# A change to a kernel

A Trainium2 kernel in Tile for eight cores. Each change is traced through the code before it is run; then its result is given, and at the end why.

## The inputs

From the reference program:

~~~python
kernel_name = 'mk_vit_tower_cls_d1_tok_img512_r4_51b2c3'
~~~

The reference program's inputs, by name, type and shape, before any split over the cores:

~~~text
x: bfloat16 [64, 3, 96, 96]
cls_tok: bfloat16 [1, 1, 128]
L0_tok_w: bfloat16 [128, 768]
L0_tok_b: bfloat16 [128]
L0_attn_Wq: bfloat16 [128, 128]
L0_attn_Wk: bfloat16 [128, 128]
L0_attn_Wv: bfloat16 [128, 128]
L0_attn_Wb: bfloat16 [8, 128]
L0_attn_mixing: bfloat16 [8, 128]
L0_attn_Wd: bfloat16 [128, 128]
L0_attn_bd: bfloat16 [128]
L0_ffn_g1: bfloat16 [128, 8]
L0_ffn_g2: bfloat16 [8, 128, 8]
L0_ffn_W1: bfloat16 [8, 8, 128, 256]
L0_ffn_b1: bfloat16 [8, 8, 256]
L0_ffn_W2: bfloat16 [8, 8, 256, 128]
L0_ffn_b2: bfloat16 [8, 8, 128]
~~~

## The kernel

This version passes the check below.

~~~python
import numpy as np
import concourse.bass as bass
import concourse.tile as tile
import ml_dtypes
from concourse import mybir
from concourse.dve_ops import TENSOR_MUL_SAT
from concourse.kernels.custom_comms.mesh import tile_mesh_allgather_device
BF = mybir.dt.bfloat16
F32 = mybir.dt.float32
F16 = mybir.dt.float16
I32 = mybir.dt.int32
ENG = mybir.EngineType
ALU = mybir.AluOpType
ACTF = mybir.ActivationFunctionType
X = mybir.AxisListType.X
L = 37
NB = 8
T = NB * L
TP = 100
NT = 3
NTOK = TP * NT
BIG = 3.0e38
ND = 1
LAG = 3
SB = 16.0
def input_shard_spec():
    return {"x": (("core_a", "core_b", "hbm"), None, None, None)}
def kernel(tc: tile.TileContext, ins: dict, outs: list) -> None:
    nc = tc.nc
    out = outs[0]
    x = ins["x"]
    consts = np.zeros((128, 128), np.float32)
    consts[:, :128] = np.eye(128)
    ind = np.zeros((2, NTOK), np.float32)
    for t in range(T):
        ind[1 if t % L == 0 else 0, t] = 1.0
    consts_d = nc.inline_tensor(consts.astype(ml_dtypes.bfloat16), name="consts_tab")
    uc = np.ones((128, 3 * TP), np.float32)
    uc[:TP, :TP] = np.triu(np.ones((TP, TP)), 1) - 1000.0 * np.eye(TP)
    io = np.zeros((128, 304), np.float32)
    io[:, 0:300] = np.arange(300)[None, :] - 1000.0
    for t in range(NT):
        io[:, 300 + t] = np.arange(128) + 128 * t - 1000.0
    uc_d = nc.inline_tensor(uc.astype(ml_dtypes.bfloat16), name="uc_tab")
    io_d = nc.inline_tensor(io.astype(np.float16), name="io_tab")
    ind_d = nc.inline_tensor(ind.astype(ml_dtypes.bfloat16), name="ind_tab")
    from contextlib import ExitStack
    with ExitStack() as es:
        wp = es.enter_context(tc.sbuf_pool(name="wp", bufs=1))
        front = ExitStack()
        dp = es.enter_context(tc.tile_pool(name="dp", bufs=1, space=bass.MemoryType.DRAM))
        ph = es.enter_context(tc.psum_pool(name="ph", bufs=1))
        vp = es.enter_context(tc.sbuf_pool(name="vp", bufs=1))
        sp = front.enter_context(tc.sbuf_pool(name="sp", bufs=1))
        pp = front.enter_context(tc.psum_pool(name="pp", bufs=1))
        def bank(shape, dtype, name):
            return pp.tile(shape, dtype, name=name, tag="w", bufs=6)
        xs = sp.tile([96, 3, 768], BF, name="xs")
        xv = x.rearrange("b c (k r) w -> c b k (r w)", r=8)
        tokw = sp.tile([128, 768], BF, name="tokw")
        wqk = sp.tile([128, 2, 128], BF, name="wqk")
        wvd_in = sp.tile([128, 2, 128], BF, name="wvd_in")
        nc.scalar.dma_start(out=tokw[:], in_=ins["L0_tok_w"][:, :])
        for c in range(3):
            eng = (nc.sync, nc.scalar, nc.sync)[c]
            for b0 in range(0, 8, 8):
                eng.dma_start(out=xs[:, c, :], in_=xv[c])
        idb = wp.tile([128, 128], BF, name="idb")
        nc.gpsimd.dma_start(out=idb[:], in_=consts_d[:, :])
        bw = sp.tile([64, 2, 256], BF, name="bw")
        nc.gpsimd.dma_start(out=bw[:, 0, :], in_=ins["L0_ffn_b1"].rearrange("g e h -> (g e) h"))
        nc.gpsimd.dma_start(out=bw[:, 1, :], in_=ins["L0_ffn_W1"].rearrange("g e d h -> (g e) d h")[:, 127, :])
        mw = sp.tile([16, 128], BF, name="mw")
        nc.gpsimd.dma_start(out=mw[0:8], in_=ins["L0_attn_mixing"][:, :])
        nc.gpsimd.dma_start(out=mw[8:16], in_=ins["L0_attn_Wb"][:, :])
        indt = sp.tile([2, NTOK], BF, name="indt")
        nc.gpsimd.dma_start(out=indt[:], in_=ind_d[:, :])
        bc2 = sp.tile([2, 128], BF, name="bc2")
        nc.gpsimd.dma_start(out=bc2[0:1], in_=ins["L0_tok_b"][None, :])
        nc.gpsimd.dma_start(out=bc2[1:2], in_=ins["cls_tok"][0])
        nc.sync.dma_start(out=wqk[:, 0, :], in_=ins["L0_attn_Wq"][:, :])
        nc.sync.dma_start(out=wqk[:, 1, :], in_=ins["L0_attn_Wk"][:, :])
        nc.scalar.dma_start(out=wvd_in[:, 0, :], in_=ins["L0_attn_Wv"][:, :])
        nc.scalar.dma_start(out=wvd_in[:, 1, :], in_=ins["L0_attn_Wd"][:, :])
        bd = sp.tile([1, 128], BF, name="bd")
        nc.gpsimd.dma_start(out=bd[:], in_=ins["L0_attn_bd"][None, :])
        gt = wp.tile([128, 72], F32, name="gt")
        nc.gpsimd.dma_start(out=gt[:, 0:8], in_=ins["L0_ffn_g1"][:, :])
        nc.gpsimd.dma_start(out=gt[:, 8:72].rearrange("d (g e) -> d g e", g=8), in_=ins["L0_ffn_g2"].rearrange("g d e -> d g e"))
        b2n = wp.tile([64, 128], BF, name="b2n")
        nc.gpsimd.dma_start(out=b2n[:], in_=ins["L0_ffn_b2"].rearrange("g e h -> (g e) h"))
        uct = wp.tile([128, 3 * TP], BF, name="uct")
        nc.gpsimd.dma_start(out=uct[:], in_=uc_d[:, :])
        iot = wp.tile([128, 304], F16, name="iot")
        nc.gpsimd.dma_start(out=iot[:], in_=io_d[:, :])
        w1s, w2s = [], []
        for g in range(8):
            w1s.append(wp.tile([128, 8, 256], BF, name=f"w1_{g}"))
            w2s.append(wp.tile([128, 8, 2, 128], BF, name=f"w2_{g}"))
        nc.scalar.preload_act_table_set("natural_log_exp_and_others")
        ones = sp.tile([1, 128], BF, name="ones")
        nc.vector.memset(ones[:], 1.0)
        epst = sp.tile([128, 1], F32, name="epst")
        nc.vector.memset(epst[:], 1e-5)
        pT = sp.tile([128, 6, 3 * 128], BF, name="pT")
        nc.vector.memset(pT[:, :, 0:T].rearrange("p k (b l) -> p k b l", l=L)[:, :, :, 0], 0.0)
        nc.vector.memset(pT[:, :, T:], 0.0)
        onesE = sp.tile([128, 2, 2, 16], BF, name="onesE")
        nc.vector.memset(onesE[:], 0.0)
        nc.vector.memset(onesE[:, 0, 0, :], 1.0)
        nc.vector.memset(onesE[:, 1, 1, :], 1.0)
        xnT = sp.tile([128, 7 * L + 64 + 1], BF, name="xnT")
        nc.vector.memset(xnT[:, NTOK:], 0.0)
        AT = sp.tile([128, NB * 8 * L + 4], BF, name="AT")
        nc.vector.memset(AT[:, NB * 8 * L:], 0.0)
        ctxT = sp.tile([128, NTOK], BF, name="ctxT")
        nc.vector.memset(ctxT[:, T:], 0.0)
        vm = sp.tile([128, 2, 4, 4, 2, 16], BF, name="vm")
        nc.vector.memset(vm[:], 0.0)
        mine = wp.tile([128, NT, 128], BF, name="mine")
        nc.vector.memset(mine[:], 0.0)
        for g in range(2):
            nc.gpsimd.memset(w1s[g][:, 0, 0:1], 0.0)
        vrow = sp.tile([64, 256], BF, name="vrow")
        vra = sp.tile([64, 256], F32, name="vra")
        nc.gpsimd.tensor_scalar(vra[:], bw[:, 0, :], 1.0 / SB, None, op0=ALU.mult)
        nc.gpsimd.tensor_tensor(vrow[:], vra[:], bw[:, 1, :], op=ALU.subtract)
        vd = dp.tile([64, 256], BF, name="vd")
        nc.gpsimd.dma_start(out=vd[:], in_=vrow[:])
        for g in range(2, 8):
            nc.gpsimd.tensor_copy(w1s[g][0:64, 0, 0:1], vrow[:, 0:1])
        for g in range(8):
            nc.gpsimd.tensor_copy(w2s[g][0:64, 0, 0, 0:1], vrow[:, 0:1])
        def ztile(shape, dtype, name, val=0.0):
            t = wp.tile(shape, dtype, name=name)
            flat = t[:].rearrange("p " + " ".join("abc"[:len(shape) - 1]) + " -> p (" + " ".join("abc"[:len(shape) - 1]) + ")") if len(shape) > 2 else t[:]
            nc.gpsimd.memset(flat.bitcast(F32) if dtype == BF else flat, val)
            return t
        cg = ztile([128, NT, 192], BF, "cg")
        xb = ztile([128, NT, 128], BF, "xb")
        posP = ztile([128, NT, 8], F32, "posP", 5000.0)
        vbs = {}
        def load1(g):
            nc.sync.dma_start(out=w1s[g][:], in_=ins["L0_ffn_W1"][g].rearrange("e d h -> d e h"))
        def loadv(g):
            vbs[g] = vp.tile([128, 8, 256], BF, name="vb", tag="vb", bufs=3)
            nc.sync.dma_start(out=vbs[g][:], in_=vd[g * 8:(g + 1) * 8, :].partition_broadcast(128))
            nc.gpsimd.tensor_tensor(w1s[g][:], w1s[g][:], vbs[g][:], op=ALU.add)
        def load2(g):
            nc.sync.dma_start(out=w2s[g][:], in_=ins["L0_ffn_W2"][g].rearrange("e (p j) d -> p e j d", j=2))
        load1(0)
        load1(1)
        loadv(0)
        loadv(1)
        XgT = ztile([128, 8, NTOK], BF, "XgT")
        cTs = ztile([128, 8, NTOK], BF, "cTs")
        load1(2)
        load2(0)
        loadv(2)
        Ysb = ztile([128, 8, 384], BF, "Ysb")
        for g in range(3, 8):
            load1(g)
            loadv(g)
            load2(g - 2)
        load2(6)
        load2(7)
        DTb = ztile([128, 3, NT, 328], BF, "DTb")
        idf = sp.tile([128, 128], F32, name="idf")
        nid = sp.tile([100, 100], BF, name="nid")
        nc.vector.tensor_copy(idf[:], idb[:])
        nc.vector.tensor_scalar(nid[:], idb[0:100, 0:100], -1.0, None, op0=ALU.mult)
        pw = bank([128, 6, 128], BF, "pw")
        for k in range(6):
            nc.tensor.transpose(pw[:, k, :], tokw[:, k * 128:(k + 1) * 128], idb[:])
        wT = sp.tile([128, 6, 128], BF, name="wT")
        nc.scalar.copy(wT[:], pw[:])
        xr = sp.tile([96, 3, 6, 8, 16], BF, name="xr")
        for c in range(3):
            nc.vector.tensor_copy(xr[:, c], xs[:, c].rearrange("p (i w j) -> p w i j", i=8, w=6))
            pt = bank([128, 6, 96], BF, f"pt{c}")
            for w in range(6):
                nc.tensor.transpose(pt[:, w, :], xr[:, c, w].rearrange("p i j -> p (i j)"), idb[0:96, 0:96])
            ptv = pt.rearrange("p w (b k s) -> p s b k w", b=8, s=2)
            for s in range(2):
                for bh in range(2):
                    bs = slice(bh * 4, bh * 4 + 4)
                    dst = pT[:, c * 2 + s, bh * 4 * L:(bh * 4 + 4) * L].rearrange("p (b l) -> p b l", l=L)[:, :, 1:37].rearrange("p b (k w) -> p b k w", w=6)
                    if s == 0:
                        nc.vector.tensor_copy(dst, ptv[:, s, bs])
                    else:
                        nc.scalar.copy(dst, ptv[:, s, bs])
        h_ps = ph.tile([128, NT, 128], F32, name="h_ps", tag="h", bufs=1)
        first = True
        for k in range(6):
            for j in range(NT):
                nc.tensor.matmul(h_ps[:, j, :], lhsT=pT[:, k, j:384:NT], rhs=wT[:, k, :], start=first, stop=False, skip_group_check=True)
                first = False
        for j in range(NT):
            nc.tensor.matmul(h_ps[0:TP, j, :], lhsT=indt[:, j::NT], rhs=bc2[:], start=False, stop=True, skip_group_check=True)
        pm = bank([128, 16], BF, "pm")
        nc.tensor.transpose(pm[:], mw[:], idb[0:16, 0:16])
        mwT = sp.tile([128, 16], F32, name="mwT")
        nc.vector.tensor_scalar(mwT[:], pm[:], 0.25, None, op0=ALU.mult)
        wkm = sp.tile([128, 8, 128], BF, name="wkm")
        for h in range(8):
            nc.vector.tensor_scalar(wkm[:, h, :], wqk[:, 1, :], mwT[:, h:h + 1], None, op0=ALU.mult)
        M = sp.tile([128, 8, 128], BF, name="M")
        for i in range(2):
            pM = bank([128, 4, 128], F32, f"pM{i}")
            nc.tensor.matmul(pM[:], lhsT=wqk[:, 0, :], rhs=wkm[:, i * 4:(i + 1) * 4, :], start=True, stop=True)
            nc.scalar.copy(M[:, i * 4:(i + 1) * 4, :], pM[:])
        wvd = sp.tile([128, 2, 128], BF, name="wvd")
        pv = bank([128, 2, 128], BF, "pv")
        nc.tensor.transpose(pv[:, 0, :], wvd_in[:, 0, :], idb[:])
        nc.tensor.transpose(pv[:, 1, :], wvd_in[:, 1, :], idb[:])
        nc.scalar.copy(wvd[:], pv[:])
        def layernorm(outs_, name, mid=None):
            st = sp.tile([TP, NT, 6], F32, name=name + "st")
            mv = sp.tile([TP, NT, 2], F32, name=name + "mv")
            lv = sp.tile([TP, NT], F32, name=name + "lv")
            rs = sp.tile([TP, NT], F32, name=name + "rs")
            for j in range(NT):
                nc.vector.bn_stats(st[:, j, :], h_ps[0:TP, j, :])
                nc.vector.bn_aggr(mv[:, j, :], st[:, j, :])
            nc.scalar.activation(lv[:], mv[:, :, 1], ACTF.Ln, bias=epst[0:TP, :])
            nc.scalar.activation(rs[:], lv[:], ACTF.Exp, scale=-0.5)
            if mid is not None:
                mid()
            for j in range(NT):
                nc.vector.tensor_scalar(outs_[:, j, :], h_ps[0:TP, j, :], mv[:, j, 0:1], rs[:, j:j + 1], op0=ALU.subtract, op1=ALU.mult)
        xn = sp.tile([TP, NT, 128], BF, name="xn")
        layernorm(xn, "l1")
        pxt = bank([128, NT, TP], BF, "pxt")
        for j in range(NT):
            nc.tensor.transpose(pxt[:, j, :], xn[:, j, :], idb[0:TP, 0:TP])
        nc.vector.tensor_copy(xnT[:, 0:NTOK].rearrange("p (t j) -> p j t", j=NT), pxt[:])
        ATv = AT[:, 0:NB * 8 * L].rearrange("p (b h l) -> p b h l", b=NB, h=8)
        for h in range(8):
            pA = bank([128, T], F32, f"pA{h}")
            nc.tensor.matmul(pA[:], lhsT=M[:, h, :], rhs=xnT[:, 0:T], start=True, stop=True)
            pAv = pA.rearrange("p (b l) -> p b l", b=NB)
            if h % 2 == 0:
                nc.vector.tensor_scalar(ATv[:, :, h, :], pAv, mwT[:, 8 + h:9 + h], None, op0=ALU.add)
            else:
                nc.scalar.activation(ATv[:, :, h, :], pAv, ACTF.Identity, bias=mwT[:, 8 + h:9 + h])
        sb127 = sp.tile([128, 1], F32, name="sb127")
        nc.vector.tensor_scalar(sb127[:], idb[:, 127:128], SB, None, op0=ALU.mult)
        for j in range(NT):
            nc.tensor.matmul(h_ps[0:TP, j, :], lhsT=ones[:, 0:TP], rhs=bd[:], start=False, stop=False, skip_group_check=True)
        pvv = bank([128, 4, 128], F32, "pvv")
        for b in range(8):
            o = 64 * (b % 2)
            nc.tensor.matmul(pvv[o:o + 64, b // 2, :], lhsT=xnT[:, b * L:b * L + 64], rhs=wvd[:, 0, :], start=True, stop=True, tile_position=(0, o))
        mxs, PTs = [], []
        pSs, pSTs = [], []
        for i in range(4):
            pS = bank([100, 6, L], F32, f"pS{i}")
            for q in range(6):
                b, ch = 2 * i + q // 3, q % 3
                o = b * 8 * L + ch * 100
                nc.tensor.matmul(pS[:, q, :], lhsT=AT[:, o:o + 100], rhs=xnT[:, b * L:(b + 1) * L], start=True, stop=True)
            mx = sp.tile([100, 6], BF, name=f"mx{i}")
            nc.vector.tensor_reduce(mx[:], pS[:], axis=X, op=ALU.max)
            mxs.append(mx)
        pvw = pvv.rearrange("p i (h two c) -> p i h two c", two=2, c=16)
        nc.scalar.copy(vm[:, 0, :, :, 0, :], pvw[:, :, :, 0, :])
        nc.scalar.copy(vm[:, 1, :, :, 1, :], pvw[:, :, :, 1, :])
        pCD = [pp.tile([128, 2, 4, L], F32, name="pCD0", tag="y", bufs=1), bank([128, 2, 4, L], F32, "pCD1")]
        for i in range(4):
            pST = bank([128, 8 * L], F32, f"pST{i}")
            for u in range(2):
                b, o = 2 * i + u, 64 * u
                nc.tensor.matmul(pST[o:o + 64, :], lhsT=xnT[:, b * L:b * L + 64], rhs=AT[:, b * 8 * L:(b + 1) * 8 * L], start=True, stop=False, tile_position=(0, o), skip_group_check=True)
            for u in range(2):
                o = 64 * u
                for ch in range(3):
                    n = 100 if ch < 2 else 96
                    nc.tensor.matmul(pST[o:o + 64, ch * 100:ch * 100 + n], lhsT=mxs[i][:, u * 3 + ch:u * 3 + ch + 1].to_broadcast([100, 64]), rhs=nid[:, 0:n], start=False, stop=ch == 2, tile_position=(0, o), skip_group_check=True)
            PT = sp.tile([128, 8, L], BF, name=f"PT{i}")
            nc.scalar.activation(PT[:], pST.rearrange("p (h l) -> p h l", h=8), ACTF.Exp)
            PTs.append(PT)
        for i in range(4):
            for which in (1, 0):
                for hq in range(4):
                    for par in range(2):
                        for u in range(2):
                            o = 64 * u
                            lt = (vm[o:o + L, par, i, hq] if which == 0 else onesE[o:o + L, par]).rearrange("p a c -> p (a c)")
                            nc.tensor.matmul(pCD[u][32 * hq:32 * hq + 32, which, i, :], lhsT=lt, rhs=PTs[i][o:o + L, 2 * hq + par, :],
                                             start=par == 0, stop=par == 1, tile_position=(o, 32 * hq), skip_group_check=True)
        ctv = ctxT[:, 0:T].rearrange("p (i u l) -> p u i l", u=2, l=L)
        for u in range(2):
            rD = sp.tile([128, 4, L], F32, name=f"rD{u}")
            lD = sp.tile([128, 4, L], F32, name=f"lD{u}")
            nc.scalar.activation(lD[:], pCD[u][:, 1], ACTF.Ln)
            nc.scalar.activation(rD[:], lD[:], ACTF.Exp, scale=-1.0)
            nc.vector.tensor_tensor(ctv[:, u], pCD[u][:, 0], rD[:], op=ALU.mult)
        for j in range(NT):
            nc.tensor.matmul(h_ps[0:TP, j, :], lhsT=ctxT[:, j:NTOK:NT], rhs=wvd[:, 1, :], start=False, stop=True, skip_group_check=True)
        xf = sp.tile([TP, NT, 128], F32, name="xf")
        layernorm(xf, "l2")
        pxf = bank([128, NT, TP], F32, "pxf")
        for j in range(NT):
            nc.tensor.transpose(pxf[:, j, :], xf[:, j, :], idf[0:TP, 0:TP])
        xfT = sp.tile([128, NTOK], F32, name="xfT")
        nc.vector.tensor_copy(xfT[:], pxf.rearrange("p j t -> p (j t)"))
        xbT = wp.tile([128, NTOK], BF, name="xbT")
        nc.scalar.activation(xbT[:], pxf.rearrange("p j t -> p (j t)"), ACTF.Identity, bias=sb127[:])
        nc.scalar.copy(xb[0:TP], xf[:])
        nc.vector.tensor_scalar(xb[0:TP, :, 127], xf[:, :, 127], SB, None, op0=ALU.add)
        pl = bank([TP, NT, 72], F32, "pl")
        for j in range(NT):
            nc.tensor.matmul(pl[:, j, :], lhsT=xfT[:, j * TP:(j + 1) * TP], rhs=gt[:], start=True, stop=True)
        plv = pl.rearrange("p j (r e) -> p j r e", e=8)
        w1g = sp.tile([TP, NT, 8], F32, name="w1g")
        selg = wp.tile([TP, NT, 8], BF, name="selg")
        def router(r0, r1, nm):
            R = r1 - r0
            def rt(name, last=8):
                return sp.tile([TP, NT, R, last] if last else [TP, NT, R], F32, name=name + nm)
            def bcl(ap):
                return ap.unsqueeze(3).to_broadcast([TP, NT, R, 8])
            lg = plv[:, :, r0:r1, :]
            m1, lz, ez, u2, m2, sel, cu, den, rden = rt("m1", 0), rt("lz"), rt("ez"), rt("u2"), rt("m2", 0), rt("sel"), rt("cu"), rt("den", 0), rt("rden", 0)
            nc.vector.tensor_reduce(m1[:], lg, axis=X, op=ALU.max)
            nc.vector.tensor_tensor(lz[:], lg, bcl(m1[:]), op=ALU.subtract)
            nc.scalar.activation(ez[:], lz[:], ACTF.Exp)
            nc.vector.tensor_scalar(u2[:], lz[:], 0.0, -1e30, op0=ALU.is_ge, op1=ALU.mult)
            nc.vector.tensor_tensor(u2[:], u2[:], lz[:], op=ALU.add)
            nc.vector.tensor_reduce(m2[:], u2[:], axis=X, op=ALU.max)
            nc.scalar.activation(den[:], m2[:], ACTF.Exp)
            nc.vector.tensor_tensor(sel[:], lz[:], bcl(m2[:]), op=ALU.is_ge)
            nc.vector.tensor_tensor(cu[:], sel[:], ez[:], op=ALU.mult)
            nc.vector.tensor_scalar(den[:], den[:], 1.0, None, op0=ALU.add)
            nc.vector.reciprocal(rden[:], den[:])
            if r0 == 0:
                nc.vector.tensor_tensor(w1g[:], cu[:, :, 0, :], rden[:, :, 0:1].to_broadcast([TP, NT, 8]), op=ALU.mult)
            a = max(r0, 1)
            n = r1 - a
            c1 = sp.tile([TP, NT, n], F32, name="c1" + nm)
            nc.vector.tensor_tensor(c1[:], w1g[:, :, a - 1:r1 - 1], rden[:, :, a - r0:], op=ALU.mult)
            nc.vector.tensor_tensor(cg[0:TP, :, (a - 1) * 8:(r1 - 1) * 8].rearrange("p j (g e) -> p j g e", e=8), cu[:, :, a - r0:, :], c1.unsqueeze(3).to_broadcast([TP, NT, n, 8]), op=ALU.mult)
            if r0 == 0:
                nc.vector.tensor_copy(selg[:], sel[:, :, 0, :])
        router(0, 1 + ND, "a")
        cntI = wp.tile([1, 3, 8], I32, name="cntI")
        cntF = wp.tile([1, 2, 8], F32, name="cntF")
        ppos = bank([TP, 4, 8], F32, "ppos")
        def slots():
            for j in range(NT):
                for i in range(j + 1):
                    nc.tensor.matmul(ppos[:, j, :], lhsT=uct[0:TP, 0:TP] if i == j else uct[0:TP, TP:2 * TP], rhs=selg[:, i, :], start=i == 0, stop=i == j, skip_group_check=True)
            for i in range(NT):
                nc.tensor.matmul(ppos[:, 3, :], lhsT=uct[0:TP, TP:2 * TP], rhs=selg[:, i, :], start=i == 0, stop=i == NT - 1, skip_group_check=True)
            nc.vector.tensor_scalar(cntI[:, 0], ppos[0:1, 3, :], 48.0, None, op0=ALU.max)
            nc.vector.tensor_copy(posP[0:TP], ppos[:, 0:3, :])
            for t in range(2):
                nc.vector.tensor_scalar(cntF[:, t], ppos[0:1, 3, :], 128.0 * (t + 1), 124.0, op0=ALU.is_gt, op1=ALU.mult)
            nc.vector.tensor_scalar(cntI[:, 1:3], cntF[:], 4.0, None, op0=ALU.add)
        slots()
        router(1 + ND, 9, "b")
        why = "computed as max(count, 48) with a count of at most 300, or as 4 or 128"
        front.close()
        hp = es.enter_context(tc.sbuf_pool(name="hp", bufs=1))
        pz = es.enter_context(tc.psum_pool(name="pz", bufs=1))
        def misc(shape, dtype, name):
            return pz.tile(shape, dtype, name=name, tag="w", bufs=2)
        regs = {}
        def load_regs(engs, row, key, lo, hi, why):
            for eng, e in engs:
                _, vals = nc.values_load_multi_w_load_instructions(cntI[0:1, row, :], engines=[eng], min_val=lo, max_val=hi, skip_runtime_bounds_check_because=why)
                shapes = [(key, row * 8, [])]
                if eng == ENG.Activation:
                    shapes.append(("2n", 24, [(512, 2)]))
                for q in range(2):
                    for nm, base, outer in shapes:
                        rs = [e.shape_register(base + q * 4 + i) for i in range(4)]
                        e.move_shape(rs, [[(1, vals[q * 4 + i])] + outer for i in range(4)])
                        for i in range(4):
                            regs[eng, nm, q * 4 + i] = rs[i]
        def rP(ap, g):
            return ap.shape_from_register(regs[ENG.PE, "n", g])
        def rA(ap, g, key="n"):
            return ap.shape_from_register(regs[ENG.Activation, key, g])
        def rV(ap, g):
            return ap.shape_from_register(regs[ENG.DVE, "n", g])
        D = hp.tile([128, 8, NT, NTOK], BF, name="D")
        cd = dp.tile([8, 8, NTOK], BF, name="cd")
        cbs = {}
        def onehot(g):
            for j in range(NT):
                nc.vector.tensor_scalar(rV(D[:, g, j, :], g), rV(iot[:, 0:NTOK], g), posP[:, j, g:g + 1], None, op0=ALU.is_equal)
        def prep(g):
            px = misc([128, NTOK], F32, "px")
            for j in range(NT):
                nc.tensor.matmul(rP(px[:], g), lhsT=xb[:, j, :], rhs=rP(D[:, g, j, :], g), start=j == 0, stop=j == NT - 1)
            nc.scalar.activation(rA(XgT[:, g, :], g), rA(px[:], g), ACTF.Copy)
            slot_gates(g)
        def slot_gates(g):
            pg = misc([128, NTOK], F32, "pg")
            for j in range(NT):
                nc.tensor.matmul(rP(pg[:], g), lhsT=cg[:, j, 8 * g:8 * g + 128], rhs=rP(D[:, g, j, :], g), start=j == 0, stop=j == NT - 1)
            nc.scalar.activation(rA(cTs[0:8, g, :], g), rA(pg[0:8, :], g), ACTF.Copy)
        pb = wp.tile([128, 8, NTOK], F16, name="pb")
        def posbc(g):
            pq = misc([128, NTOK], F32, "pq")
            for j in range(NT):
                nc.tensor.matmul(pq[:, j * TP:NTOK], lhsT=selg[:, j, g:g + 1].to_broadcast([TP, 128]), rhs=uct[0:TP, 0:NTOK - j * TP], start=j == 0, stop=j == NT - 1, skip_group_check=True)
            nc.scalar.copy(pb[:, g, :], pq[:])
        iof = wp.tile([128, NT], F32, name="iof")
        nc.vector.tensor_copy(iof[:], iot[:, 300:303])
        Xes, hs, ys = {}, {}, {}
        def gate(g, e0, e1):
            if e0 == 0:
                Xes[g] = hp.tile([128, 8, NTOK], BF, name="Xe", tag="Xe", bufs=2)
            for e in range(e0, e1):
                pc = misc([128, NTOK], F32, "pc")
                nc.tensor.matmul(rP(pc[:], g), lhsT=idb[:, e:e + 1].to_broadcast([128, 128]), rhs=rP(cTs[:, g, :], g), start=True, stop=True)
                nc.vector.custom_op(TENSOR_MUL_SAT, out=rV(Xes[g][:, e, :], g), in0=rV(pc[:], g), in1=rV(XgT[:, g, :], g), s0=BIG, s1=-BIG)
        def spread(k):
            g, e = k // 8, k % 8
            if e == 0:
                Xes[g] = hp.tile([128, 8, NTOK], BF, name="Xe", tag="Xe", bufs=2)
            pc = misc([128, NTOK], F32, "pc")
            for j in range(NT):
                nc.tensor.matmul(pc[:, j * TP:(j + 1) * TP], lhsT=cg[:, j, k:k + 1].to_broadcast([128, 128]), rhs=idb[:, 0:TP], start=True, stop=True, skip_group_check=True)
            nc.vector.tensor_tensor(Xes[g][:, e, :], pc[:], xbT[:], op=ALU.mult)
        def layer1(k):
            g, e = k // 8, k % 8
            w1v = w1s[g].rearrange("d e (p j) -> d e j p", j=2)
            fP = (lambda ap, g: ap) if g < ND else rP
            z = pz.tile([128, 2, 512], F32, name="z", tag="z", bufs=2)
            for j in range(2):
                nc.tensor.matmul(fP(z[:, j, 0:NTOK], g), lhsT=w1v[:, e, j, :], rhs=fP(Xes[g][:, e, :], g), start=True, stop=True)
            h = hp.tile([128, 2, 512], BF, name="h", tag="h", bufs=6)
            hs[k] = h
            if g < ND:
                nc.scalar.activation(h[:, :, 0:NTOK], z[:, :, 0:NTOK], ACTF.Relu)
            else:
                nc.scalar.activation(rA(h[:, :, 0:NTOK], g, "2n"), rA(z[:, :, 0:NTOK], g, "2n"), ACTF.Relu)
        def layer2(k):
            g, e = k // 8, k % 8
            fP, fA = (lambda ap, g: ap,) * 2 if g < ND else (rP, rA)
            if e == 0:
                ys[g] = pz.tile([128, NTOK], F32, name="yg", tag="y", bufs=1)
            h = hs.pop(k)
            for j in range(2):
                nc.tensor.matmul(fP(ys[g][:], g), lhsT=w2s[g][:, e, j, :], rhs=fP(h[:, j, 0:NTOK], g), start=e == 0 and j == 0, stop=e == 7 and j == 1, skip_group_check=True)
            if e == 7:
                nc.scalar.activation(fA(Ysb[:, g, 0:NTOK], g), fA(ys[g][:], g), ACTF.Copy)
        def combine(g):
            if g < ND:
                for j in range(NT):
                    nc.tensor.matmul(h_ps[0:TP, j, :], lhsT=Ysb[:, g, j * TP:(j + 1) * TP], rhs=idb[:], start=False, stop=True, skip_group_check=True)
                return
            pY = misc([128, NT, 128], BF, "pY")
            for t in range(NT):
                nc.tensor.transpose(pY[:, t, :], Ysb[:, g, t * 128:(t + 1) * 128], idb[:])
            Yt = hp.tile([128, NT, 128], BF, name="Yt", tag="Yt", bufs=2)
            nc.vector.tensor_copy(Yt[:], pY[:])
            for t in range(NT):
                for j in range(NT):
                    lhsT = DTs[g][:, t, j * TP:j * TP + 128]
                    if t == 0:
                        nc.tensor.matmul(h_ps[:, j, :], lhsT=lhsT, rhs=Yt[:, t, :], start=False, stop=True, skip_group_check=True)
                    else:
                        rg = regs[ENG.PE, f"t{t}", g]
                        nc.tensor.matmul(h_ps[:, j, :].shape_from_register(rg), lhsT=lhsT, rhs=Yt[:, t, :].shape_from_register(rg), start=False, stop=True, skip_group_check=True)
        DTs = {}
        def onehot_t(g):
            DT = DTb[:, g % 3]
            DTs[g] = DT
            for t in range(NT):
                nc.vector.tensor_scalar(DT[:, t, 0:NTOK], pb[:, g, :], iof[:, t:t + 1], None, op0=ALU.is_equal)
        def bias2():
            pcT = misc([64, NT, TP], BF, "pcT")
            for j in range(NT):
                nc.tensor.transpose(pcT[:, j, :], cg[0:TP, j, 0:64], idb[0:TP, 0:TP])
            cT = hp.tile([64, NT, TP], BF, name="cT")
            nc.vector.tensor_copy(cT[:], pcT[:])
            for j in range(NT):
                nc.tensor.matmul(h_ps[0:TP, j, :], lhsT=cT[:, j, :], rhs=b2n[:], start=False, stop=True, skip_group_check=True)
        spread(0)
        spread(1)
        side = {}
        def at(k, *fs):
            side.setdefault(k, []).extend(fs)
        c = lambda f, *a: (lambda: f(*a))
        for k in range(2, 8 * ND):
            at(k - 2, c(spread, k))
        q = 8 * ND - 8
        at(q + 1, c(load_regs, ((ENG.PE, nc.tensor), (ENG.Activation, nc.scalar), (ENG.DVE, nc.vector)), 0, "n", 48, NTOK, why))
        at(q + 2, c(onehot, ND))
        at(q + 3, c(prep, ND))
        at(q + 4, c(gate, ND, 0, 2))
        at(q + 5, c(gate, ND, 2, 4), c(onehot, ND + 1))
        at(q + 6, c(gate, ND, 4, 6), c(prep, ND + 1))
        at(q + 7, c(gate, ND, 6, 8), c(load_regs, ((ENG.PE, nc.tensor),), 1, "t1", 4, 128, why), c(load_regs, ((ENG.PE, nc.tensor),), 2, "t2", 4, 128, why))
        for g in range(ND, 8):
            b = 8 * g
            if g < 7:
                for e in range(8):
                    at(b + e, c(gate, g + 1, e, e + 1))
            if g < 6:
                at(b + 1, c(onehot, g + 2))
                at(b + 3, c(prep, g + 2))
            if g == ND:
                at(b + 4, bias2)
            at(b + 4, c(posbc, g))
            at(b + 6, c(onehot_t, g))
        for g in range(8):
            at(8 * g + 8 + LAG + 2, c(combine, g))
        for k in range(64 + LAG):
            if k < 64:
                layer1(k)
            if k >= LAG:
                layer2(k - LAG)
            for f in side.pop(k, []):
                f()
        for k in sorted(side):
            for f in side[k]:
                f()
        nc.vector.tensor_copy(mine[0:TP], h_ps[0:TP])
        every = hp.tile([128, 8, NT * 128], BF, name="every")
        tile_mesh_allgather_device(tc, every[:], mine.rearrange("p j d -> p (j d)"), "R p f -> S p R f", replica_groups=[list(range(8))])
        ov = out.rearrange("(r b) l d -> r (b l) d", r=8)
        n = T // NT
        nc.sync.dma_start(out=ov[:, 0:n * NT, :].rearrange("r (p j) d -> p r (j d)", j=NT), in_=every[0:n])
        nc.scalar.dma_start(out=ov[:, n * NT:T, :].rearrange("r (p j) d -> p r (j d)", p=1), in_=every[n:n + 1, :, 0:(T - n * NT) * 128])
~~~

## The check

Each version is built for the chip and then run in the instruction-level simulator with its race detector on. The run must end, and the outputs must be finite and agree with the reference within bounds. A version can fail by a data race, a semaphore race, a deadlock, NaN or inf, wrong values, a read of memory that it has not written, or a refusal by the build. The simulator fills memory that was never written with NaN and refuses most reads of bytes that still belong to an earlier tile. Tile gives a tile its slot at its first write; tiles of one tag take their slots in the order in which the code first writes them, while other ready work may be reordered; a deadlock over slots is found when the kernel is built.

## Change 1, to the kernel above

~~~diff
--- before.py
+++ after.py
@@ -414,9 +414,9 @@
             if e0 == 0:
                 Xes[g] = hp.tile([128, 8, NTOK], BF, name="Xe", tag="Xe", bufs=2)
             for e in range(e0, e1):
-                pc = misc([128, NTOK], F32, "pc")
-                nc.tensor.matmul(rP(pc[:], g), lhsT=idb[:, e:e + 1].to_broadcast([128, 128]), rhs=rP(cTs[:, g, :], g), start=True, stop=True)
-                nc.vector.custom_op(TENSOR_MUL_SAT, out=rV(Xes[g][:, e, :], g), in0=rV(pc[:], g), in1=rV(XgT[:, g, :], g), s0=BIG, s1=-BIG)
+                pc = misc([128, NTOK], F32, "pc")[:]
+                nc.tensor.matmul(rP(pc, g), lhsT=idb[:, e:e + 1].to_broadcast([128, 128]), rhs=rP(cTs[:, g, :], g), start=True, stop=True)
+                nc.vector.custom_op(TENSOR_MUL_SAT, out=rV(Xes[g][:, e, :], g), in0=rV(pc, g), in1=rV(XgT[:, g, :], g), s0=BIG, s1=-BIG)
         def spread(k):
             g, e = k // 8, k % 8
             if e == 0:
@@ -448,16 +448,21 @@
                 nc.tensor.matmul(fP(ys[g][:], g), lhsT=w2s[g][:, e, j, :], rhs=fP(h[:, j, 0:NTOK], g), start=e == 0 and j == 0, stop=e == 7 and j == 1, skip_group_check=True)
             if e == 7:
                 nc.scalar.activation(fA(Ysb[:, g, 0:NTOK], g), fA(ys[g][:], g), ACTF.Copy)
+        Yts = {}
+        def flip(g):
+            if g < ND:
+                return
+            pY = misc([128, NT, 128], BF, "pY")
+            for t in range(NT):
+                nc.tensor.transpose(pY[:, t, :], Ysb[:, g, t * 128:(t + 1) * 128], idb[:])
+            Yts[g] = hp.tile([128, NT, 128], BF, name="Yt", tag="Yt", bufs=2)
+            nc.vector.tensor_copy(Yts[g][:], pY[:])
         def combine(g):
             if g < ND:
                 for j in range(NT):
                     nc.tensor.matmul(h_ps[0:TP, j, :], lhsT=Ysb[:, g, j * TP:(j + 1) * TP], rhs=idb[:], start=False, stop=True, skip_group_check=True)
                 return
-            pY = misc([128, NT, 128], BF, "pY")
-            for t in range(NT):
-                nc.tensor.transpose(pY[:, t, :], Ysb[:, g, t * 128:(t + 1) * 128], idb[:])
-            Yt = hp.tile([128, NT, 128], BF, name="Yt", tag="Yt", bufs=2)
-            nc.vector.tensor_copy(Yt[:], pY[:])
+            Yt = Yts[g]
             for t in range(NT):
                 for j in range(NT):
                     lhsT = DTs[g][:, t, j * TP:j * TP + 128]
@@ -509,7 +514,8 @@
             at(b + 4, c(posbc, g))
             at(b + 6, c(onehot_t, g))
         for g in range(8):
-            at(8 * g + 8 + LAG + 2, c(combine, g))
+            at(8 * g + 8 + LAG + 1, c(flip, g))
+            at(8 * g + 8 + LAG + 3, c(combine, g))
         for k in range(64 + LAG):
             if k < 64:
                 layer1(k)
~~~

### Trace

1. The diff, in order.
 - `gate`: `pc` becomes `misc([128, NTOK], F32, "pc")[:]`, and the matmul and the custom op use `rP(pc, g)` and `rV(pc, g)`. Tag "w" in PSUM, two slots.
 - New dict `Yts` and function `flip(g)`: allocates `pY` (tag "w"), makes three transposes of `Ysb[:, g]`, stores a `Yt` tile (tag "Yt", bufs=2) in `Yts[g]`, and copies `pY` into it.
 - `combine` loses that block and reads `Yt = Yts[g]`.
 - Schedule: `combine` moves from `8g+13` to `8g+14`, and `flip` is placed at `8g+12`.

2. Gate operands. `pc` is now an access pattern over the whole [128, 300] tile, the same pattern that `pc[:]` gave twice before. The question is whether using one object twice could make the PE registers leak into the DVE operand. `rP` is `ap.shape_from_register(regs[ENG.PE, "n", g])`, `rV` the same with `ENG.DVE`, and each call's returned value is what becomes the operand. The printed uses all consume that return value and none relies on the receiver being changed. The internals of the method are not printed, so a mutating method is not excluded by the lines; nothing shown suggests one.

3. Lifetime of that tile. After the line, only the pattern is held in Python, not the tile. Tile's release depends on all accessors of the tile, so the slot is held until the custom op has read it. The first write, and so the slot, still comes at the matmul. Elsewhere `DT = DTb[:, g % 3]` and `lg = plv[:, :, r0:r1, :]` are likewise held patterns used several times. The bytes written and read agree: both operands are shaped by count n of group g, so DVE reads only the n columns that PE wrote.

4. Who writes `Ysb[:, g]` before `flip(g)` reads it. `layer2(k - LAG)` with e == 7 runs at k = 8g+7+3 = 8g+10 and writes `fA(Ysb[:, g, 0:NTOK], g)`. For g=1 that is k=18, and `flip(1)` is at k=20; for g=4, 42 and 44; for g=7, 66 and 68. The transposes read columns 0..383. Columns past the register count come from `ztile([128, 8, 384], BF, "Ysb")`, which is zero. The write precedes the read in program order, so Tile carries the RAW dependency from ACT to PE.

5. Does every `combine(g)` find `Yts[g]`? For g=0 `flip` returns at once, and `combine(0)` takes its `g < ND` branch and never touches the dict. For g=1: flip at 20, combine at 22. For g=6: 60 and 62. For g=7: 68 and 70. The main loop covers k = 0..66, so 68 and 70 remain in `side`; `for k in sorted(side)` visits 68 first, then 70. No KeyError, and the `mine` copy comes after both.

6. "Yt" slots. Sequence of first writes: flip(1) at 20, flip(2) at 28, flip(3) at 36. Its readers: combine(1) at 22, combine(2) at 30. flip(3) reuses the slot of g=1, whose last reads are written at k=22, before k=36. At most one is pending in program order at any allocation, so two slots suffice. The copy fills [128, 3, 128] completely, and `combine` reads `Yt[:, t, :]` with at most 128 columns. No stale bytes.

7. "w" slots and the possibility of a cycle. At k=20 (b+4 of group 2) the list order is `gate(3,4,5)`, `posbc(2)`, then `flip(1)`. First writes: pc, pq, pY. pc is freed by the DVE custom op, which needs XgT and the pc matmul. pq is freed by an ACT copy that needs only pq. pY needs one of these slots and `Ysb[:, 1]`, already written at k=18 by ACT. pY is freed by the DVE copy into Yt, which needs a Yt slot held by an earlier combine at most. Each wait points to an earlier instruction in order. At k=12 `flip(0)` allocates nothing, so the neighbouring `bias2` is unaffected. At k=68 no other "w" tile follows. No cycle.

8. PE neighbours. Between `flip(g)` and `combine(g)` PE runs layers, gates and, at 8g+13, other side work. pY occupies 3*128*2 = 768 bytes, inside one bank. The PSUM page of the Trainium skill says a 2-byte transpose writes pairs as 4-byte words, which lands right for unit step and an even, aligned run: each `pY[:, t, :]` is 128 elements starting at 256·t bytes. It also clears the bank's bits, but pY is a tile of its own, and two live tiles never share a bank, so `h_ps`, `yg` and `z` keep theirs. The next user of the slot starts with `start=True`.

9. `h_ps` accumulation. All combine matmuls use `start=False` on a bank started long before by the patch matmuls, so shifting one by one trip only changes the order of fp32 additions. No read of `h_ps` lies between; its reader is the final `mine` copy, after k=70.

10. One-hot lifetime. `onehot_t(g)` writes `DTb[:, g % 3]` at 8g+6; the next writer of that slice is `onehot_t(g+3)` at 8g+30; combine reads at 8g+14. For g=4: written 38, read 46, overwritten by g=7 at 62. The later read still holds the right table. Registers "t1" and "t2" are loaded at k=7, before the first use at k=22.

11. Operand legality. DVE reads pY in PSUM and writes SBUF; PE reads `Ysb` and `idb` in SBUF. These are the moved lines unchanged, with one PSUM input for the copy. For `custom_op`, one input in PSUM and one in SBUF, as before. No pool grows, since tags, shapes and bufs are the same.

12. Weighing. The riskiest new access is `Yts[g]` read two trips after its fill, closed by flip at `8g+12` preceding combine at `8g+14`, including 68 before 70 in the sorted tail. The reuse of one pattern in `gate` is the residual doubt, resting on `shape_from_register` returning a new pattern. No fault was found; the forecast is that the version passes.

Verdict before the run: it passes the check (chance of passing: 93 in 100).

### Result

The version passed the check.

## Why change 1 passed

A near version was refused by the build:

~~~text
AssertionError: matmul output must be fp32 out.dtype=bfloat16
~~~

From that version to this one:

~~~diff
--- before.py
+++ after.py
@@ -365,5 +365,5 @@
         pz = es.enter_context(tc.psum_pool(name="pz", bufs=1))
         def misc(shape, dtype, name):
-            return pz.tile(shape, dtype, name=name, tag="w", bufs=3)
+            return pz.tile(shape, dtype, name=name, tag="w", bufs=2)
         regs = {}
         def load_regs(engs, row, key, lo, hi, why):
@@ -414,7 +414,6 @@
             if e0 == 0:
                 Xes[g] = hp.tile([128, 8, NTOK], BF, name="Xe", tag="Xe", bufs=2)
-            pcs = misc([128, 2, 512], BF, "pc")
             for e in range(e0, e1):
-                pc = pcs[:, e % 2, 0:NTOK]
+                pc = misc([128, NTOK], F32, "pc")[:]
                 nc.tensor.matmul(rP(pc, g), lhsT=idb[:, e:e + 1].to_broadcast([128, 128]), rhs=rP(cTs[:, g, :], g), start=True, stop=True)
                 nc.vector.custom_op(TENSOR_MUL_SAT, out=rV(Xes[g][:, e, :], g), in0=rV(pc, g), in1=rV(XgT[:, g, :], g), s0=BIG, s1=-BIG)
@@ -431,5 +430,5 @@
             w1v = w1s[g].rearrange("d e (p j) -> d e j p", j=2)
             fP = (lambda ap, g: ap) if g < ND else rP
-            z = pz.tile([128, 2, 512], BF, name="z", tag="z", bufs=3)
+            z = pz.tile([128, 2, 512], F32, name="z", tag="z", bufs=2)
             for j in range(2):
                 nc.tensor.matmul(fP(z[:, j, 0:NTOK], g), lhsT=w1v[:, e, j, :], rhs=fP(Xes[g][:, e, :], g), start=True, stop=True)
@@ -506,6 +505,6 @@
             b = 8 * g
             if g < 7:
-                for e in range(0, 8, 2):
-                    at(b + e, c(gate, g + 1, e, e + 2))
+                for e in range(8):
+                    at(b + e, c(gate, g + 1, e, e + 1))
             if g < 6:
                 at(b + 1, c(onehot, g + 2))
~~~

The place that could most easily have broken is the gate's PSUM tile, which the change rewrites. It stays right because `pc = misc([128, NTOK], F32, "pc")[:]` keeps the matmul output fp32; layer 1's `z = pz.tile([128, 2, 512], F32, name="z", tag="z", bufs=2)` does the same.

The near version declared `pcs` and `z` as BF, and both are written by `nc.tensor.matmul`. The message states the rule, "matmul output must be fp32", and the PSUM page of the Trainium skill says the same for trn2. It names no tile. Likely `z` stops first, since `layer1(0)` is traced at k=0 and the first `gate` at k=4.

The BF tiles paid for the extra buffers: one bank each, so 3 "w" + 3 "z" + 1 "y" + 1 `h_ps` = 8. In fp32 a `z` is 4096 bytes, two banks, so 2 + 4 + 1 + 1 = 8.

`pY` may stay BF because a transpose writes the input dtype uncast. The split itself holds: flip at 8g+12 follows the `Ysb` write at 8g+10 and precedes combine at 8g+14; for g=7 that is 66, 68 and 70.

The trace in hindsight. The forecast was right. Steps 4 to 7 decided it; their trip numbers recount correctly. Step 9 is false where it says the shift "only changes the order of fp32 additions": in the code the `h_ps` sequence is unchanged, `bias2` at 12, then combines at 14, 22 up to 70, where they were 13, 21 up to 69. Step 8 names other side work at 8g+13, where the schedule lists only a gate, and nothing for g=6 and g=7; no conclusion turns on it. Step 11 calls the operands legal without testing the matmul output's dtype, the rule that the near version broke. Step 2 left open whether `shape_from_register` alters its receiver, whose lines are not printed; the pass shows that reusing one `pc` did no harm here.

To carry over. When a change rewrites a PSUM tile's declaration, check the dtype against the instruction that writes it: on trn2 a matmul output must be fp32, while a transpose writes its input's dtype.
